# A change to a kernel

A Trainium2 kernel in raw Bass. Each change is traced through the code before it is run; then its result is given, and at the end why.

## The inputs

The reference program's inputs, by name, type and shape:

~~~text
L0_attn_x: float32 [16, 256, 256]
L0_attn_Wq_sem: float32 [256, 512]
L0_attn_Wk_sem: float32 [256, 128]
L0_attn_Wq_geo: float32 [256, 512]
L0_attn_Wk_geo: float32 [256, 128]
L0_attn_Wv: float32 [256, 256]
L0_attn_Wo: float32 [1024, 256]
L0_attn_logit_scale: float32 [16]
L0_ffn_w_router: float32 [256, 128]
L0_ffn_w_gate: float32 [256, 1024]
L0_ffn_w_up: float32 [256, 1024]
L0_ffn_w_down: float32 [128, 256]
L0_ffn_amplitudes: float32 [128, 8, 2]
L0_ffn_expert_scale: float32 [128]
L0_ffn_shared_w_gate: float32 [256, 256]
L0_ffn_shared_w_up: float32 [256, 256]
L0_ffn_shared_w_down: float32 [256, 256]
L0_c: float32 [16, 256]
L0_wmod: float32 [256, 1536]
~~~

## The kernel

This version passes the check below. Parts that the changes do not touch are left out, as marked.

~~~python
from contextlib import ExitStack
import concourse.bass as bass
from concourse import mybir
ALU = mybir.AluOpType
ACT = mybir.ActivationFunctionType
F32 = mybir.dt.float32
F32R = mybir.dt.float32r
BF16 = mybir.dt.bfloat16
X = mybir.AxisListType.X
P = 128
B, T, D = 16, 256, 256
NT = B * T // P
H, HKV, DH = 16, 4, 64
NP = 2
NK = P + NP
QC, KC, VC = H * DH, HKV * DH, HKV * DH
QKV = QC + KC + VC
NE, NB = 128, 8
NCH = 5
JH = H // HKV
Z_MAX, Z_ROW = 8, 14
LN_EPS, EPS = 1e-5, 1e-8
HIDE = -float(2 ** 30)
TAKEN = -3.0e38
C_ID = 0
C_COS1 = C_ID + P
C_SIN1 = C_COS1 + 32
C_COSL = C_SIN1 + 32
C_SINL = C_COSL + 32
C_ROT = C_SINL + 32
C_POOL0 = C_ROT + 64
C_POOL1 = C_POOL0 + 4
C_WS = C_POOL1 + 4
C_DI = C_WS + 64
C_DB = C_DI + 16
NTAB = C_DB + 8
A0, A1, A2, A3, AO, FM, FR = 0, 1, 2, 3, 4, 5, 6
def build(nc, x_in, wq_sem, wk_sem, wq_geo, wk_geo, wv, wo, logit_scale, w_router, w_gate, w_up,
          w_down, amplitudes, expert_scale, sw_gate, sw_up, sw_down, c_in, wmod, table, mask_in, out):
    gates_dram = nc.dram_tensor("gates", [B, 2, D], F32, kind="Internal").ap()
    rows_dram = nc.dram_tensor("rows", [3, B, D], F32, kind="Internal").ap()
    vw_dram = nc.dram_tensor("vw", [B, NP, H, D], F32, kind="Internal").ap()
    with ExitStack() as ctx:
        def sb(name, shape, dt=F32):
            return ctx.enter_context(nc.sbuf_tensor(name, shape, dt))
        def sem(name):
            return ctx.enter_context(nc.semaphore(name))
        ps = ctx.enter_context(nc.psum_tensor("ps", [P, 8, 512], F32))
        tab = sb("tab", [P, NTAB])
        ident = tab[:, C_ID:C_ID + P]
        rot_pool, pool1 = tab[:, C_ROT:C_ROT + 68], tab[:, C_POOL1:C_POOL1 + 4]
        x = sb("x", [P, NT, D])
        st = sb("st", [P, NT, 2])
        rs1 = sb("rs1", [P, NT])
        modT = sb("modT", [P, B, 8])
        wqkv_h = sb("wqkv_h", [P, 2, QKV], F32R)
        wqkv_l = sb("wqkv_l", [P, 2, QKV], F32R)
        wo_h = sb("wo_h", [P, 8, D], F32R)
        wo_l = sb("wo_l", [P, 8, D], F32R)
        wgu_h = sb("wgu_h", [P, 2, NCH, 512], F32R)
        wgu_l = sb("wgu_l", [P, 2, NCH, 512], F32R)
        wr_h = sb("wr_h", [P, 2, NE], F32R)
        wr_l = sb("wr_l", [P, 2, NE], F32R)
        wd_h = sb("wd_h", [P, 3, D], F32R)
        wd_l = sb("wd_l", [P, 3, D], F32R)
        mix = sb("mix", [P, NB])
        kpool = sb("kpool", [P, B, 2, NP])
        kpz_h = sb("kpz_h", [P, B, 2, 2, NP], F32R)
        kpz_l = sb("kpz_l", [P, B, 2, 2, NP], F32R)
        id16 = sb("id16", [P, P], BF16)
        mask16 = sb("mask16", [P, 2, NK], BF16)
        mhalf = sb("mhalf", [P, NT])
        probs = sb("probs", [P, H, NK])
        early = sb("early", [P, 1920])
        qk = early[:, 0:QC + KC].rearrange("p (h e) -> p h e", e=DH)
        rot1 = qk[:, :, 32:64]
        rot2 = early[:, 1280:1920].rearrange("p (h e) -> p h e", e=32)
        gate_a = sb("gate_a", [P, D])
        gate_f = sb("gate_f", [P, D])
        vwb = sb("vwb", [NP * H, D])
        mod_a = sb("mod_a", [P, 4])
        mod_f = sb("mod_f", [P, 4])
        xh = sb("xh", [P, D])
        hf = sb("hf", [P, 2, P])
        hh = sb("hh", [P, 2, P], F32R)
        hl = sb("hl", [P, 2, P], F32R)
        qT_h = sb("qT_h", [P, 8, P], F32R)
        qT_l = sb("qT_l", [P, 8, P], F32R)
        kT_h = sb("kT_h", [P, 2, 2, NK], F32R)
        kT_l = sb("kT_l", [P, 2, 2, NK], F32R)
        v_h = sb("v_h", [P, 2, 2, P], F32R)
        v_l = sb("v_l", [P, 2, 2, P], F32R)
        nmax = sb("nmax", [P, H])
        psums = sb("psums", [P, H])
        rinv = sb("rinv", [P, H])
        pT_h = sb("pT_h", [P, 2, 512], F32R)
        pT_l = sb("pT_l", [P, 2, 512], F32R)
        pp = sb("pp", [P, NP, H])
        ppT = sb("ppT", [NP * H, P])
        oT_h = sb("oT_h", [P, 8, P], F32R)
        oT_l = sb("oT_l", [P, 8, P], F32R)
        upd = sb("upd", [P, 2, D])
        first_upd = upd[:, 1, :]
        both = sb("both", [P, 2048])
        stage = [both[:, 1024 * i:1024 * i + 1024] for i in range(2)]
        th = [stage[0][:, 256 * i:256 * i + 256] for i in range(2)]
        act_g = [stage[0][:, 512 + 256 * i:768 + 256 * i] for i in range(2)]
        acc = stage[1][:, 0:256]
        mixed = [stage[1][:, 256 + 128 * i:384 + 128 * i] for i in range(2)]
        xh2 = stage[1][:, 512:768]
        hf2 = stage[1][:, 768:1024].rearrange("p (h n) -> p h n", h=2)
        prod = sb("prod", [P, 4, 256])
        shared2 = sb("shared", [P, 2, 256])
        shared = [shared2[:, u] for u in range(2)]
        bst = sb("bst", [P, 6])
        beat = sb("beat", [P, 2])
        leps = sb("leps", [P, 1])
        mv = sb("mv", [P, 2])
        veps = sb("veps", [P, 1])
        rs2 = sb("rs2", [P, 1])
        fh2, fl2 = sb("fh", [P, 2, 2, P], F32R), sb("fl", [P, 2, 2, P], F32R)
        fh, fl = [fh2[:, u] for u in range(2)], [fl2[:, u] for u in range(2)]
        lg = sb("lg", [P, NE])
        top8 = sb("top8", [P, 8])
        take = sb("take", [P, 8])
        nm = sb("nm", [P, 1])
        rest = sb("rest", [P, NE])
        ex = sb("ex", [P, NE])
        zsum = sb("zsum", [P, 1])
        s4 = sb("s4", [P, 1])
        den = sb("den", [P, 2])
        rn = sb("rn", [P, 1])
        coef = sb("coef", [P, NE])
        coefT = lg
        w8 = [sb(f"w8_{u}", [P, NB]) for u in range(2)]
        mT_h = sb("mT_h", [P, 3, P], F32R)
        mT_l = sb("mT_l", [P, 3, P], F32R)
        updf = sb("updf", [P, D])
        spare = probs[:].rearrange("p h k -> p (h k)")
        c_row = spare[0:B, 0:768].rearrange("p (a d) -> p a d", a=3)
        modrow = early[0:B, 0:6 * D]
# ... lines 142 to 147 left out
        amps = sb("amps", [P, 4])
        mask_f = upd[:].rearrange("p a d -> p (a d)")[:, 0:2 * NK]
        xh0 = [early[:, 512 * i:512 * i + 256] for i in range(2)]
        xh1 = [early[:, 512 * i + 256:512 * i + 512] for i in range(2)]
        mt = [early[:, 1024 + 136 * i:1160 + 136 * i].rearrange("p (h c) -> p h c", h=2) for i in range(2)]
        hpool = early[:, 1296:1424].rearrange("p (h r b) -> p h r b", h=2, r=4)
        hp_h, hp_l = [q[:, :, 64:64 + B].rearrange("p (h r) b -> p h r b", h=2) for q in (qT_h, qT_l)]
        ht = spare[:, 0:2048].rearrange("p (h c b i) -> p h c b i", h=2, c=4, b=B)
        ht_h = [oT_h[:].rearrange("p j n -> p (j n)"), oT_l[:].rearrange("p j n -> p (j n)")]
# ... lines 157 to 174 left out
        silu_a silu_row cT_ps cT_copied mod_ps modrow_done gate_fix modT_ps modT_done gates_st z_gate_ld
        lsc_exp lsc_done amp_d mix_done mask_done const_done q_scaled piece_hi piece_lo bn1 aggr1
        stats_done rs_var rs_done a_xh a_ps a_mt a_post ht_hi ht_lo a_kps a_diag a_spread a_kp_ps a_kp
        hp_hi hp_lo z_v_ps z_v_copied z_q_ps z_kp_ps z_chain z_exp z_row_ps z_rT z_rT_hi z_rT_lo z_vT_ps
        z_vT z_vT_hi z_vT_lo z_rows_ps z_rows z_rows_st z_vw_ps z_vw z_vw_st z_zero gate_a_ld gate_f_ld
        vw_ld row_ld xh_ready hT_ps hf_ready h_hi h_lo k_ps q_ps v_ps k_sem v_hi q_sem v_lo k_m q_m k_rot
        q_rot kT_ps qT_ps kpz kT_hi kT_lo qT_hi qT_lo s_ps nmax_ready exp_done rinv_ready p_ready pT_ps
        pT_hi pT_lo o_ps oT_hi_r oT_lo_r pp_ps ppT_ready y_ps upd_ready x_mid f_bn f_var f_veps f_rs f_xh
        f_hT_ps f_hf f_hi f_lo l_ps lg_ready top_ready nm_ready take_ready rest_ready ex_ready coef_ready
        den_ready rcp_ready cT2_ps cT2_ready w_ps w8_ready gu_ps th_ready ag_ready chunk_done mix_sum
        mixed_ready m_ps mT_hi_r mT_lo_r d_ps updf_ready x_done out_st""".split()
        S = {n: sem(n) for n in names}
        block = ctx.enter_context(nc.Block())
        def d_rows(ap):
            return ap.rearrange("(h p) n -> p h n", p=P)
        def halves(stg):
            return stg[:].rearrange("p (h n) -> p h n", h=2)
        wo_rows = wo.rearrange("(t s j e) n -> s t e j n", t=2, s=2, j=JH)
        PIECES = ["m0", "m1", "m2", "kv", "qs", "qg", "o0", "o1", "rd", "g0", "u0", "g1", "u1", "sh"]
        SPLIT = PIECES[3:]
        LOADS = {"kv": 3, "o0": 2, "o1": 2, "rd": 3, "sh": 2}
        def loads_to(i):
            return 16 * sum(LOADS.get(p, 1) for p in PIECES[i % 2:i + 1:2])
# ... lines 198 to 232 left out
        def beside(v):
            return v[:].rearrange("p t s (g e) -> p t (s g) e", e=DH)[:, :, 0:4:3, :]
        def real(n):
            return not isinstance(n, int) or 0 <= n < NT
        @block.sync
        def _(sp):
            sp.dma_start(c_row[:, 0, :], c_in).then_inc(S["c_ld"], 16)
            sp.dma_start(tab[:], table).then_inc(S["tab_ld"], 16)
            sp.dma_start(mask_f, mask_in).then_inc(S["mask_ld"], 16)
            sp.dma_start(lsc[:, 0, :], logit_scale.rearrange("(a h) -> a h", a=1).to_broadcast([P, H])
                         ).then_inc(S["small_ld"], 16)
# ... lines 244 to 277 left out
            def load_x(q):
                sp.dma_start(x[:, 8 * q:8 * q + 8, :], x_tiles[:, 8 * q:8 * q + 8, :]).then_inc(S[f"x_ld{q}"], 16)
# ... lines 280 to 299 left out
            def load_values(b):
                sp.dma_start(vwb[:], vw_dram[b].rearrange("k h n -> (k h) n")).then_inc(S["vw_ld"], 16)
            def load_updates(b):
                sp.dma_start(gate_a[:], gates_dram[b, 0:1, :].to_broadcast([P, D])).then_inc(S["gate_a_ld"], 16)
                for k, (lo, hi) in enumerate(((0, 63), (63, 127), (127, 128))):
                    sp.dma_start(first_upd[lo:hi], rows_dram[k, bass.ds(b, 1), :].to_broadcast([hi - lo, D])
                                 ).then_inc(S["row_ld"], 16)
            def load_gate_f(f):
                sp.dma_start(gate_f[:], gates_dram[f, 1:2, :].to_broadcast([P, D])).then_inc(S["gate_f_ld"], 16)
            def store(f):
                for u in range(2):
                    sp.wait_ge(S["x_done"], 2 * f + u + 2)
                    sp.dma_start(out[f, P * u:P * u + P, :], x[:, 2 * f + u, :]).then_inc(S["out_st"], 16)
# ... lines 313 to 333 left out
        def _(gp):
            gp.memset(leps[:], LN_EPS)
            gp.memset(mhalf[:], -0.5).then_inc(S["const_done"], 1)
            def inverse_std(q):
                c = slice(8 * q, 8 * q + 8)
                gp.wait_ge(S["stats_done"], 2 * q + 2)
                gp.tensor_scalar(rs1[:, c], st[:, c, 1], LN_EPS, None, ALU.add).then_inc(S["rs_var"], 1)
                gp.wait_ge(S["rs_var"], q + 1)
                gp.tensor_tensor(rs1[:, c], rs1[:, c], mhalf[:, c], ALU.pow).then_inc(S["rs_done"], 1)
# ... lines 343 to 362 left out
            def keys_and_queries(b):
                gp.wait_ge(S["k_m"], b + 1)
                gp.tensor_tensor(rot1[:, H:], rot1[:, H:], rot2[:, H:], ALU.add).then_inc(S["k_rot"], 1)
                gp.wait_ge(S["q_m"], b + 1)
                gp.tensor_tensor(rot1[:, 0:H], rot1[:, 0:H], rot2[:, 0:H], ALU.add).then_inc(S["q_rot"], 1)
            def normalise(b, t):
                gp.wait_ge(S["rinv_ready"], 2 * b + t + 1)
                scale = rinv[:, 8 * t:8 * t + 8].unsqueeze(2)
                gp.tensor_tensor(pp[:, :, 8 * t:8 * t + 8].rearrange("p k h -> p h k"),
                                 probs[:, 8 * t:8 * t + 8, P:NK], scale.to_broadcast([P, 8, NP]), ALU.mult)
                gp.tensor_tensor(probs[:, 8 * t:8 * t + 8, 0:P], probs[:, 8 * t:8 * t + 8, 0:P],
                                 scale.to_broadcast([P, 8, P]), ALU.mult).then_inc(S["p_ready"], 1)
            def ln2(n):
                gp.wait_ge(S["f_var"], n + 1)
                gp.tensor_tensor(veps[:], mv[:, 1:2], leps[:], ALU.add).then_inc(S["f_veps"], 1)
                gp.wait_ge(S["f_veps"], n + 1)
                gp.tensor_tensor(rs2[:], veps[:], mhalf[:, 0:1], ALU.pow).then_inc(S["f_rs"], 1)
            def mix_sum(n, u, k):
                gp.wait_ge(S["chunk_done"], NCH * n + k + 1 + 2)
                if k == 2:
                    if not (isinstance(n, int) and n == 0):
                        gp.wait_ge(S["mixed_ready"], n)
                    gp.tensor_tensor(acc, prod[:, 0, :], prod[:, 1, :], ALU.add).then_inc(S["mix_sum"], 1)
                else:
                    gp.wait_ge(S["mix_sum"], 3 * n + k - 2)
                    gp.tensor_tensor(acc, acc, prod[:, k - 1, :], ALU.add).then_inc(S["mix_sum"], 1)
                if k == 4:
                    gp.wait_ge(S["mix_sum"], 3 * n + 3)
# ... lines 391 to 423 left out
        def _(pe):
            def mm3(out_, lh, ll, rh, rl, start, stop, **kw):
                pe.matmul(out_, lh, rh, start=start, stop=False, **kw)
                pe.matmul(out_, lh, rl, start=False, stop=False, **kw)
                return pe.matmul(out_, ll, rh, start=False, stop=stop, **kw)
# ... lines 429 to 446 left out
            with pe.Fori(0, B // 2) as i:
                for p in range(2):
                    pe.wait_ge(S["a_xh"], 2 * i + p + 1)
                    for h in range(2):
                        o = ps[:, p, P * h:P * h + 68]
                        pe.matmul(o, xh0[p][:, P * h:P * h + P], rot_pool, start=True, stop=False,
                                  skip_group_check=True)
                        ins = pe.matmul(o[:, 64:68], xh1[p][:, P * h:P * h + P], pool1, start=False, stop=True,
                                        skip_group_check=True)
                    ins.then_inc(S["a_ps"], 1)
            pe.wait_ge(S["hp_lo"], 1)
            pe.wait_ge(S["piece_lo"], 3)
            for t in range(2):
                for h in range(2):
                    c = QC + P * t
                    mm3(ps[:, 4, 64 + 32 * t:96 + 32 * t], wqkv_h[:, h, c:c + P], wqkv_l[:, h, c:c + P],
                        hp_h[:, h, 0:2, :], hp_l[:, h, 0:2, :], h == 0, h == 1)
            for k, r in enumerate((3, 0, 1)):
                for h in range(2):
                    ins = mm3(ps[0:B, k // 2, 256 * (k % 2):256 * (k % 2) + 256], hp_h[:, h, r, :], hp_l[:, h, r, :],
                              wqkv_h[:, h, QC + KC:QKV], wqkv_l[:, h, QC + KC:QKV], h == 0, h == 1)
            ins.then_inc(S["z_v_ps"], 1)
            for t in range(2):
                for h in range(2):
                    ins = mm3(ps[0:B, 2 + t, :], hp_h[:, h, 2, :], hp_l[:, h, 2, :],
                              wqkv_h[:, h, 512 * t:512 * t + 512], wqkv_l[:, h, 512 * t:512 * t + 512],
                              h == 0, h == 1)
# ... lines 474 to 477 left out
            for a in range(2):
                for u in range(2):
                    for k in range(NP):
                        c = B * 16 * (NP * a + k) + P * u
                        for h in range(2):
                            ins = mm3(ps[:, 6 + a, P * (NP * u + k):P * (NP * u + k) + P], ht_h[h][:, c:c + P],
                                      ht_l[h][:, c:c + P], wk[0][:, h], wk[1][:, h], h == 0, h == 1)
            ins.then_inc(S["a_kps"], 1)
            def z_rows_T():
                pe.wait_ge(S["z_v_copied"], 1)
                for r in range(2):
                    for t in range(2):
                        ins = pe.transpose(ps[:, 6, 16 * (2 * r + t):16 * (2 * r + t) + 16],
                                           vrow[r][:, P * t:P * t + P], ident[0:B, 0:B])
                pe.wait_ge(S["z_chain"], Z_ROW)
                for j in range(8):
                    ins = pe.transpose(ps[:, 6, 64 + 16 * j:80 + 16 * j],
                                       tmpq[:, 2 * j:2 * j + 2, :], ident[0:B, 0:B])
                ins.then_inc(S["z_row_ps"], 1)
            def z_rows():
                pe.wait_ge(S["z_rT_lo"], 1)
                pe.wait_ge(S["z_vw"], 15)
                for j in range(8):
                    ins = mm3(ps[0:48, 7, 0:D], rT_h[:, j, :], rT_l[:, j, :], wo_h[:, j, :], wo_l[:, j, :],
                              j == 0, j == 7)
                ins.then_inc(S["z_rows_ps"], 1)
            def z_vw(p):
                j, s = p // 2, p % 2
                if p == 0:
                    pe.wait_ge(S["z_vT_lo"], 1)
                    pe.wait_ge(S["piece_lo"], 5)
                if p == 1:
                    pe.wait_ge(S["z_rT"], 1)
                if p >= 3:
                    pe.wait_ge(S["z_vw"], p - 2)
                r = slice(64 * s, 64 * s + 64)
                mm3(ps[0:NP * B, 5 + p % 3, 0:D], vT_h[r, j // 4, :], vT_l[r, j // 4, :], wo_h[r, j, :], wo_l[r, j, :],
                    True, True).then_inc(S["z_vw_ps"], 1)
            def to_features(b):
                pe.wait_ge(S["xh_ready"], b + 1)
                for h in range(2):
                    ins = pe.transpose(ps[:, A3, P * h:P * h + P], xh[:, P * h:P * h + P], ident)
                ins.then_inc(S["hT_ps"], 1)
            def project(b):
                pe.wait_ge(S["h_lo"], b + 1)
                if not (isinstance(b, int) and b == 0):
                    pe.wait_ge(S["exp_done"], 8 * b)
                for bank, lo, n in ((A2, QC, KC), (A0, 0, 512), (A1, 512, 512)):
                    for h in range(2):
                        ins = mm3(ps[:, bank, 0:n], hh[:, h, :], hl[:, h, :], wqkv_h[:, h, lo:lo + n],
                                  wqkv_l[:, h, lo:lo + n], h == 0, h == 1)
                    if bank == A2:
                        ins.then_inc(S["k_ps"], 1)
                ins.then_inc(S["q_ps"], 1)
            def project_v(b):
                if not (isinstance(b, int) and b == 0):
                    pe.wait_ge(S["pT_lo"], 4 * b)
                for h in range(2):
                    ins = mm3(ps[:, A3, 256:512], hh[:, h, :], hl[:, h, :], wqkv_h[:, h, QC + KC:QKV],
                              wqkv_l[:, h, QC + KC:QKV], h == 0, h == 1)
                ins.then_inc(S["v_ps"], 1)
            def keys_T(b):
                pe.wait_ge(S["k_rot"], b + 1)
                for t in range(2):
                    ins = pe.transpose(ps[:, A2, P * t:P * t + P], qk[:, H + 2 * t:H + 2 * t + 2, :], ident)
                ins.then_inc(S["kT_ps"], 1)
            def queries_T(b):
                pe.wait_ge(S["q_rot"], b + 1)
                for t in range(2):
                    for j in range(4):
                        p = 8 * t + 2 * j
                        ins = pe.transpose(ps[:, A0 + t, P * j:P * j + P], qk[:, p:p + 2, :], ident)
                    ins.then_inc(S["qT_ps"], 1)
            def scores(b, g):
                if g == 0:
                    pe.wait_ge(S["kT_lo"], b + 1)
                    pe.wait_ge(S["qT_lo"], 2 * b + 2)
                if g >= 3:
                    pe.wait_ge(S["exp_done"], 8 * b + g - 2)
                o = ps[:, A0 + g % 3, 0:2 * NK].rearrange("p (s k) -> p s k", k=NK)
                pe.matmul(o, id16[:], mask16[:], start=True, stop=False)
                mm3(o, qT_h[:, g, :], qT_l[:, g, :], kT_h[:, g // 4], kT_l[:, g // 4], False, True
                    ).then_inc(S["s_ps"], 1)
            def probs_T(b, t, s, more=True):
                n = 4 * b + 2 * t + s
                if s == 0:
                    pe.wait_ge(S["p_ready"], 2 * b + t + 1)
                if t == 0 and s == 0:
                    pe.wait_ge(S["v_lo"], b + 1)
                    if more:
                        pe.wait_ge(S["hf_ready"], b + 2)
                if t or s:
                    pe.wait_ge(S["pT_lo"], n)
                for j in range(4):
                    ins = pe.transpose(ps[:, A3, P * j:P * j + P], probs[:, 8 * t + 2 * j + s, 0:P], ident)
                ins.then_inc(S["pT_ps"], 1)
            def values(b, t):
                if t:
                    pe.wait_ge(S["oT_lo_r"], 2 * b + 1)
                for s in range(2):
                    pe.wait_ge(S["pT_lo"], 4 * b + 2 * t + s + 1)
                    ins = mm3(ps[:, AO, :], v_h[:, t, s, :], v_l[:, t, s, :], pT_h[:, s, :], pT_l[:, s, :],
                              s == 0, s == 1)
                ins.then_inc(S["o_ps"], 1)
            def pooled_T(b):
                pe.wait_ge(S["p_ready"], 2 * b + 2)
                pe.wait_ge(S["oT_lo_r"], 2 * b + 2)
                pe.transpose(ps[0:NP * H, AO, 256:384], pp[:].rearrange("p k h -> p (k h)"), ident
                             ).then_inc(S["pp_ps"], 1)
            def project_out(b):
                pe.wait_ge(S["oT_lo_r"], 2 * b + 2)
                pe.wait_ge(S["ppT_ready"], b + 1)
                pe.wait_ge(S["vw_ld"], 16 * b + 16)
                pe.matmul(ps[:, AO, 0:D], ppT[:], vwb[:], start=True, stop=False)
                for j in range(8):
                    ins = mm3(ps[:, AO, 0:D], oT_h[:, j, :], oT_l[:, j, :], wo_h[:, j, :], wo_l[:, j, :],
                              False, j == 7)
                ins.then_inc(S["y_ps"], 1)
            def f_features(n, u):
                pe.wait_ge(S["f_xh"], n + 1)
                if not (isinstance(n, int) and n == 0):
                    pe.wait_ge(S["w8_ready"], n)
                for h in range(2):
                    ins = pe.transpose(ps[:, FM, P * h:P * h + P], xh2[:, P * h:P * h + P], ident)
                ins.then_inc(S["f_hT_ps"], 1)
            def f_inner_T(n, u):
                pe.wait_ge(S["mixed_ready"], n + 1)
                if real(n + 2):
                    pe.wait_ge(S["f_hf"], n + 3)
                elif n == NT - 2:
                    pe.wait_ge(S["w8_ready"], NT)
                else:
                    pe.wait_ge(S["x_done"], NT)
                pe.transpose(ps[:, FM, 0:P], mixed[u], ident)
                for h in range(2):
                    ins = pe.transpose(ps[:, FM, P * (h + 1):P * (h + 2)], shared[u][:, P * h:P * h + P], ident)
                ins.then_inc(S["m_ps"], 1)
            def f_logits(n, u):
                pe.wait_ge(S["f_lo"], n + 1)
                if real(n - 2):
                    pe.wait_ge(S["mT_lo_r"], n - 1)
                for h in range(2):
                    ins = mm3(ps[:, FM, 256:384], fh[u][:, h, :], fl[u][:, h, :], wr_h[:, h, :], wr_l[:, h, :],
                              h == 0, h == 1)
                ins.then_inc(S["l_ps"], 1)
            def f_down(n):
                pe.wait_ge(S["mT_lo_r"], n + 1)
                if real(n + 2):
                    pe.wait_ge(S["top_ready"], n + 3)
                for k in range(3):
                    ins = mm3(ps[:, FM, 0:D], mT_h[:, k, :], mT_l[:, k, :], wd_h[:, k, :], wd_l[:, k, :],
                              k == 0, k == 2)
                ins.then_inc(S["d_ps"], 1)
            def f_coefT(n):
                pe.wait_ge(S["coef_ready"], n + 1)
                if real(n - 2):
                    pe.wait_ge(S["x_done"], n)
                pe.transpose(ps[:, FM, 384:512], coef[:], ident).then_inc(S["cT2_ps"], 1)
            def f_weights(n):
                pe.wait_ge(S["cT2_ready"], n + 1)
                pe.matmul(ps[:, FM, 0:NB], coefT[:], mix[:], start=True, stop=True).then_inc(S["w_ps"], 1)
            def f_chunk(n, u, k):
                bank = FR + (k + u) % 2
                pe.wait_ge(S["chunk_done"], NCH * n + k + 1)
                if k == 0:
                    pe.wait_ge(S["f_lo"], n + 1)
                for h in range(2):
                    ins = mm3(ps[:, bank, :], fh[u][:, h, :], fl[u][:, h, :], wgu_h[:, h, k, :],
                              wgu_l[:, h, k, :], h == 0, h == 1)
                ins.then_inc(S["gu_ps"], 1)
# ... lines 648 to 783 left out
            project_v(0)
            pe.wait_ge(S["mask_done"], 1)
            pe.wait_ge(S["z_zero"], 2)
            pe.wait_ge(S["mix_done"], 1)
# ... lines 788 to 793 left out
            body(B, False, False)
            body(B + 1, False, False)
        @block.scalar
        def _(act):
            act.wait_ge(S["small_ld"], 48)
            act.activation(lsc[:, 1, :], lsc[:, 0, :], ACT.Exp).then_inc(S["lsc_exp"], 1)
            act.wait_ge(S["c_ld"], 16)
            act.activation(c_row[:, 1, :], c_row[:, 0, :], ACT.Tanh, scale=0.5).then_inc(S["silu_t"], 1)
            for n in range(3):
                act.wait_ge(S["mod_ps"], n + 1)
                act.copy(modrow[:, 512 * n:512 * n + 512], ps[0:B, n, :]).then_inc(S["mod_ld"], 1)
            def split(i):
                name = SPLIT[i]
                if name in ("qs", "qg"):
                    act.wait_ge(S["q_scaled"], 1 + ("qs", "qg").index(name))
                else:
                    act.wait_ge(S[f"stage_ld{(i + 3) % 2}"], loads_to(i + 3))
                views = split_views(name, stage[(i + 3) % 2])
                for k, (src, hi, lo) in enumerate(views):
                    ins = act.copy(hi, src)
                    if k == len(views) - 1:
                        ins.then_inc(S["piece_hi"], 1)
# ... lines 816 to 820 left out
            def z_exp():
                act.wait_ge(S["z_chain"], Z_MAX)
                act.activation(sm127[:, 2:4, :], sm127[:, 0:2, :], ACT.Exp).then_inc(S["z_exp"], 1)
            def z_vw(p):
                act.wait_ge(S["z_vw_ps"], p + 1)
                if p == 8:
                    act.wait_ge(S["z_vw_st"], 32)
                act.copy(vws[:, p % 8, :], ps[0:NP * B, 5 + p % 3, 0:D]).then_inc(S["z_vw"], 1)
            def hidden(b):
                act.wait_ge(S["hT_ps"], b + 1)
                for h in range(2):
                    ins = act.activation(hf[:, h, :], ps[:, A3, P * h:P * h + P], ACT.Identity,
                                         bias=mod_a[:, 2 + h:3 + h], scale=mod_a[:, h:h + 1])
                ins.then_inc(S["hf_ready"], 1)
                act.wait_ge(S["hf_ready"], b + 1)
                act.copy(hh[:], hf[:]).then_inc(S["h_hi"], 1)
            def semantic_k(b):
                act.wait_ge(S["k_ps"], b + 1)
                act.copy(qk[:, H:, 0:32], ps[:, A2, 0:KC].rearrange("p (g e) -> p g e", e=DH)[:, :, 0:32]
                         ).then_inc(S["k_sem"], 1)
            def split_v(b):
                act.wait_ge(S["v_ps"], b + 1)
                act.copy(beside(v_h), ps[:, A3, 256:512].rearrange("p (t s e) -> p t s e", t=2, s=2)
                         ).then_inc(S["v_hi"], 1)
            def semantic_q(b):
                act.wait_ge(S["q_ps"], b + 1)
                act.copy(qk[:, 0:H, 0:32], ps[:, A0:A0 + 2, :].rearrange("p a (h e) -> p (a h) e", e=DH)[:, :, 0:32]
                         ).then_inc(S["q_sem"], 1)
            def split_k(b):
                act.wait_ge(S["kT_ps"], b + 1)
                for s in range(2):
                    r = slice(64 * s, 64 * s + 64)
                    ins = act.copy(kT_h[r, :, s, 0:P], ps[r, A2, 0:256].rearrange("p (t k) -> p t k", t=2))
                ins.then_inc(S["kT_hi"], 1)
            def split_q(b):
                for t in range(2):
                    act.wait_ge(S["qT_ps"], 2 * b + t + 1)
                    act.copy(qT_h[:, 4 * t:4 * t + 4, :], ps[:, A0 + t, :].rearrange("p (j k) -> p j k", j=4)
                             ).then_inc(S["qT_hi"], 1)
            def exps(b, g):
                act.wait_ge(S["nmax_ready"], 8 * b + g + 1)
                for s in range(2):
                    h = 2 * g + s
                    ins = act.activation(probs[:, h, :], ps[:, A0 + g % 3, NK * s:NK * s + NK], ACT.Exp,
                                         bias=nmax[:, h:h + 1], accum_out=psums[:, h:h + 1])
                ins.then_inc(S["exp_done"], 1)
            def split_probs(b, t, s):
                act.wait_ge(S["pT_ps"], 4 * b + 2 * t + s + 1)
                act.copy(pT_h[:, s, :], ps[:, A3, :]).then_inc(S["pT_hi"], 1)
            def split_out(b, t):
                act.wait_ge(S["o_ps"], 2 * b + t + 1)
                act.copy(oT_h[:, 4 * t:4 * t + 4, :], ps[:, AO, :].rearrange("p (j k) -> p j k", j=4)
                         ).then_inc(S["oT_hi_r"], 1)
            def pooled(b):
                act.wait_ge(S["pp_ps"], b + 1)
                act.copy(ppT[:], ps[0:NP * H, AO, 256:384]).then_inc(S["ppT_ready"], 1)
            def f_hidden(n, u):
                act.wait_ge(S["f_hT_ps"], n + 1)
                for h in range(2):
                    ins = act.activation(hf2[:, h, :], ps[:, FM, P * h:P * h + P], ACT.Identity,
                                         bias=mod_f[:, 2 + h:3 + h], scale=mod_f[:, h:h + 1])
                ins.then_inc(S["f_hf"], 1)
                act.wait_ge(S["f_hf"], n + 1)
                act.copy(fh[u][:], hf2).then_inc(S["f_hi"], 1)
            def f_route(n):
                act.wait_ge(S["nm_ready"], n + 1)
                act.activation(ex[:], lg[:], ACT.Exp, bias=nm[:, 0:1], accum_out=zsum[:]).then_inc(S["ex_ready"], 1)
            def f_coefT(n):
                act.wait_ge(S["cT2_ps"], n + 1)
                act.copy(coefT[:], ps[:, FM, 384:512]).then_inc(S["cT2_ready"], 1)
            def f_tanh(n, u, k):
                act.wait_ge(S["gu_ps"], NCH * n + k + 1)
                act.activation(th[(k + u) % 2], ps[:, FR + (k + u) % 2, 0:256], ACT.Tanh, scale=0.5
                               ).then_inc(S["th_ready"], 1)
            def f_inner(n):
                act.wait_ge(S["m_ps"], n + 1)
                act.copy(mT_h[:], ps[:, FM, 0:384].rearrange("p (k n) -> p k n", k=3)).then_inc(S["mT_hi_r"], 1)
# ... lines 898 to 1000 left out
            split_v(0)
            body(0, True, True)
            act.wait_ge(S["z_vw_st"], 64)
            body(1, True, True)
            with act.Fori(2, B - 1) as b:
                body(b, True, True)
            body(B - 1, True, False)
            body(B, False, False)
            body(B + 1, False, False)
        @block.vector
        def _(ve):
            cs1, sn1 = tab[:, C_COS1:C_COS1 + 32], tab[:, C_SIN1:C_SIN1 + 32]
            def carrier(s, value):
                ve.wait_ge(s, value)
                ve.tensor_copy(beat[:, 1:2], beat[:, 0:1])
            def over_heads(ap, n):
                return ap.unsqueeze(1).to_broadcast([ap.shape[0], n, ap.shape[1]])
            def rotate_products(m1, m2, src, cs, sn, n):
                ve.tensor_tensor(m1, src[:, :, 32:64], over_heads(cs, n), ALU.mult)
                ve.tensor_tensor(m2[:, :, 0:16], src[:, :, 48:64], over_heads(sn[:, 0:16], n), ALU.mult)
                return ve.tensor_tensor(m2[:, :, 16:32], src[:, :, 32:48], over_heads(sn[:, 16:32], n), ALU.mult)
            def statistics(q):
                ve.wait_ge(S[f"x_ld{q}"], 16)
                with ve.Fori(2 * q, 2 * q + 2) as i:
                    for u in range(4):
                        ins = ve.bn_stats(bst4[:, u, :], x[:, 4 * i + u, :])
                    ins.then_inc(S["bn1"], 1)
                    carrier(S["bn1"], i + 1)
                    for u in range(4):
                        ins = ve.bn_aggr(mv4[:, u, :], bst4[:, u, :])
                    ins.then_inc(S["aggr1"], 1)
                    ve.wait_ge(S["aggr1"], i + 1)
                    ve.tensor_scalar(st[:, bass.ds(4 * i, 4), :], mv4[:], 1.0, None, ALU.mult
                                     ).then_inc(S["stats_done"], 1)
            ve.wait_ge(S["silu_t"], 1)
            ve.scalar_tensor_tensor(c_row[:, 1, :], c_row[:, 1, :], 1.0, c_row[:, 0, :], ALU.add, ALU.mult
                                    ).then_inc(S["silu_a"], 1)
            ve.wait_ge(S["silu_a"], 1)
            ve.tensor_scalar(c_row[:, 2, :], c_row[:, 1, :], 0.5, None, ALU.mult).then_inc(S["silu_row"], 1)
            ve.wait_ge(S["cT_ps"], 1)
            ve.tensor_copy(cT[:], ps[:, AO, 0:32].rearrange("p (h b) -> p h b", h=2)).then_inc(S["cT_copied"], 1)
            ve.wait_ge(S["mask_ld"], 16)
            ve.tensor_copy(mask16[:], mask_f.rearrange("p (a k) -> p a k", a=2))
            ve.wait_ge(S["tab_ld"], 16)
            ve.tensor_copy(id16[:], ident).then_inc(S["mask_done"], 1)
            ve.memset(take[:], TAKEN)
            ve.memset(beat[:], 0.0)
            ve.memset(den[:], 0.0).then_inc(S["chunk_done"], 2)
            ve.memset(rn[:], 0.0).then_inc(S["x_done"], 1)
            ve.wait_ge(S["lsc_exp"], 1)
            ve.tensor_scalar(lsc[:, 0, :], lsc[:, 1, :], 32.0 ** -0.5, None, ALU.mult).then_inc(S["lsc_done"], 1)
            ve.wait_ge(S["small_ld"], 48)
            ve.tensor_tensor(amp[:], amp[:], amp[:], ALU.mult).then_inc(S["amp_d"], 1)
            ve.wait_ge(S["amp_d"], 1)
            ve.tensor_tensor(ampp[:], amp[:, :, 0], amp[:, :, 1], ALU.add).then_inc(S["amp_d"], 1)
            ve.wait_ge(S["amp_d"], 2)
            ve.tensor_reduce(amps[:, 0:1], ampp[:], X, ALU.add).then_inc(S["amp_d"], 1)
            ve.wait_ge(S["amp_d"], 3)
            ve.tensor_scalar(amps[:, 1:2], amps[:, 0:1], EPS, None, ALU.add).then_inc(S["amp_d"], 1)
            ve.wait_ge(S["amp_d"], 4)
            ve.reciprocal(amps[:, 3:4], amps[:, 1:2]).then_inc(S["amp_d"], 1)
            ve.wait_ge(S["amp_d"], 5)
            ve.tensor_scalar(mix[:], ampp[:], amps[:, 3:4], amps[:, 2:3], ALU.mult, ALU.mult
                             ).then_inc(S["mix_done"], 1)
            for q in range(2):
                statistics(q)
            ve.wait_ge(S["mod_ld"], 3)
            gates = modrow.rearrange("p (a k d) -> p a k d", a=2, k=3)[:, :, 2, :]
            ups = modrow.rearrange("p (a k d) -> p a k d", a=2, k=3)[:, :, 1, :]
            g_sign, g_neg = upd[0:B], prod[0:B, 0:2, :]
            ve.tensor_scalar(ups, ups, 1.0, None, ALU.add).then_inc(S["modrow_done"], 4)
            ve.wait_ge(S["mask_done"], 1)
            ve.tensor_scalar(g_sign, gates, 0.0, 2.0, ALU.is_ge, ALU.mult).then_inc(S["gate_fix"], 1)
            ve.wait_ge(S["gate_fix"], 1)
            ve.tensor_scalar(g_neg, gates, -1.0, None, ALU.mult).then_inc(S["gate_fix"], 1)
            ve.wait_ge(S["gate_fix"], 2)
            ve.tensor_tensor(gates, gates, g_neg, ALU.max).then_inc(S["gate_fix"], 1)
            ve.wait_ge(S["gate_fix"], 3)
            ve.tensor_scalar(gates, gates, 0.25, None, ALU.max).then_inc(S["gate_fix"], 1)
            ve.wait_ge(S["gate_fix"], 4)
            ve.scalar_tensor_tensor(gates, g_sign, -1.0, gates, ALU.add, ALU.mult).then_inc(S["gate_fix"], 1)
            ve.wait_ge(S["modT_ps"], 1)
            ve.tensor_copy(modT[:], ps[:, AO, 32:160].rearrange("p (k b) -> p b k", k=8)).then_inc(S["modT_done"], 1)
# ... lines 1084 to 1087 left out
            ve.wait_ge(S["z_zero"], 1)
            for k in (kT_h, kT_l):
                for s in range(2):
                    r = slice(64 - 64 * s, 128 - 64 * s)
# ... lines 1092 to 1100 left out
            def first_norm(b, p):
                for u, dst in ((0, xh0[p]), (1, xh1[p])):
                    ins = ve.tensor_scalar(dst, x[:, 2 * b + u, :], st[:, 2 * b + u, 0:1],
                                           rs1[:, bass.ds(2 * b + u, 1)], ALU.subtract, ALU.mult)
                ins.then_inc(S["a_xh"], 1)
            def first_scaled(b, p):
                ve.wait_ge(S["a_ps"], b + 1)
                if not (isinstance(b, int) and b < 2):
                    ve.wait_ge(S["a_post"], b - 1)
                ve.tensor_tensor(mt[p], ps[:, p, 0:2 * P].rearrange("p (h c) -> p h c", h=2)[:, :, 0:68],
                                 modT[:, b, 0:2].unsqueeze(2).to_broadcast([P, 2, 68]), ALU.mult
                                 ).then_inc(S["a_mt"], 1)
            def first_shifted(b, p):
                ve.wait_ge(S["a_mt"], b + 1)
                for h in range(2):
                    shift = modT[:, b, 2 + h:3 + h]
                    ve.tensor_scalar(hpool[:, h, :, b], mt[p][:, h, 64:68], shift, None, ALU.add)
                    ins = ve.scalar_tensor_tensor(ht[:, h, :, b, :],
                                                  tab[:, C_WS:C_WS + 64].rearrange("p (c i) -> p c i", i=16), shift,
                                                  mt[p][:, h, 0:64].rearrange("p (c i) -> p c i", i=16),
                                                  ALU.mult, ALU.add)
                ins.then_inc(S["a_post"], 1)
# ... lines 1123 to 1143 left out
            def link(ins):
                z[0] += 1
                ins.then_inc(S["z_chain"], 1)
                ve.wait_ge(S["z_chain"], z[0])
            def z_scores(k):
                for t in range(2):
                    kk = kprow[:, k, P * t:P * t + P].unsqueeze(1).to_broadcast([B, 4, P])
                    q4 = q127[:, 8 * t:8 * t + 8, :].rearrange("p (j s) e -> p j (s e)", j=4)
                    d4 = dots[:, 8 * t:8 * t + 8, :].rearrange("p (j s) e -> p j (s e)", j=4)
                    ins = ve.tensor_tensor(d4, q4, kk, ALU.mult)
                link(ins)
                link(ve.tensor_reduce(s127[:, k, :], dots, X, ALU.add))
            def z_max():
                link(ve.tensor_tensor(sm127[:, 4, :], s127[:, 0, :], s127[:, 1, :], ALU.max))
                for k in range(NP):
                    ins = ve.tensor_tensor(sm127[:, k, :], s127[:, k, :], sm127[:, 4, :], ALU.subtract)
                link(ins)
                assert z[0] == Z_MAX
            def z_probs():
                ve.wait_ge(S["z_exp"], 1)
                link(ve.tensor_tensor(sm127[:, 4, :], sm127[:, 2, :], sm127[:, 3, :], ALU.add))
                link(ve.reciprocal(sm127[:, 5, :], sm127[:, 4, :]))
                for k in range(NP):
                    ins = ve.tensor_tensor(s127[:, k, :], sm127[:, 2 + k, :], sm127[:, 5, :], ALU.mult)
                link(ins)
            def z_weigh(k):
                for t in range(2):
                    dst = (dots, tmpq)[k][:, 8 * t:8 * t + 8, :].rearrange("p (j s) e -> p j s e", j=4)
                    vv = vrow[1 + k][:, P * t:P * t + P].rearrange("p (s e) -> p s e", s=2).unsqueeze(1)
                    pp = s127[:, k, 8 * t:8 * t + 8].rearrange("p (j s) -> p j s", j=4).unsqueeze(3)
                    ins = ve.tensor_tensor(dst, vv.to_broadcast([B, 4, 2, DH]), pp.to_broadcast([B, 4, 2, DH]),
                                           ALU.mult)
                link(ins)
            def z_row():
                link(ve.tensor_tensor(tmpq, tmpq, dots, ALU.add))
                assert z[0] == Z_ROW
            def z_split():
# ... lines 1181 to 1193 left out
            def z_rows():
                ve.wait_ge(S["z_rows_ps"], 1)
                ve.wait_ge(S["z_gate_ld"], 48)
                ve.tensor_tensor(rows_sb, ps[0:48, 7, 0:D], gate_a[0:48], ALU.mult).then_inc(S["z_rows"], 1)
            def normed(b):
                ve.tensor_scalar(mod_a[:], modT[:, b, 0:4], 1.0, None, ALU.mult)
                ve.tensor_scalar(xh[:], x[:, 2 * b + 1, :], st[:, 2 * b + 1, 0:1], rs1[:, bass.ds(2 * b + 1, 1)],
                                 ALU.subtract, ALU.mult).then_inc(S["xh_ready"], 1)
            def split_h(b):
                ve.wait_ge(S["h_hi"], b + 1)
                ve.tensor_tensor(hl[:], hf[:], hh[:].bitcast(F32), ALU.subtract).then_inc(S["h_lo"], 1)
            def rotate_k(b):
                ve.wait_ge(S["k_sem"], b + 1)
                rotate_products(rot1[:, H:], rot2[:, H:], ps[:, A2, 0:KC].rearrange("p (g e) -> p g e", e=DH),
                                cs1, sn1, HKV).then_inc(S["k_m"], 1)
            def split_v(b):
                ve.wait_ge(S["v_hi"], b + 1)
                ve.tensor_tensor(beside(v_l), ps[:, A3, 256:512].rearrange("p (t s e) -> p t s e", t=2, s=2),
                                 beside(v_h).bitcast(F32), ALU.subtract).then_inc(S["v_lo"], 1)
            def rotate_q(b):
                ve.wait_ge(S["q_sem"], b + 1)
                rotate_products(rot1[:, 0:H], rot2[:, 0:H],
                                ps[:, A0:A0 + 2, :].rearrange("p a (h e) -> p (a h) e", e=DH),
                                cs1, sn1, H).then_inc(S["q_m"], 1)
            def split_k(b):
                ve.wait_ge(S["kT_hi"], b + 1)
                for s in range(2):
                    r = slice(64 * s, 64 * s + 64)
                    ins = ve.tensor_tensor(kT_l[r, :, s, 0:P], ps[r, A2, 0:256].rearrange("p (t k) -> p t k", t=2),
                                           kT_h[r, :, s, 0:P].bitcast(F32), ALU.subtract)
                ve.tensor_scalar(kT_h[:, :, :, P:NK], kpz_h[:, b], 1.0, None, ALU.mult)
                ve.tensor_scalar(kT_l[:, :, :, P:NK], kpz_l[:, b], 1.0, None, ALU.mult).then_inc(S["kT_lo"], 1)
            def split_q(b):
                for t in range(2):
                    ve.wait_ge(S["qT_hi"], 2 * b + t + 1)
                    ve.tensor_tensor(qT_l[:, 4 * t:4 * t + 4, :], ps[:, A0 + t, :].rearrange("p (j k) -> p j k", j=4),
                                     qT_h[:, 4 * t:4 * t + 4, :].bitcast(F32), ALU.subtract
                                     ).then_inc(S["qT_lo"], 1)
            def maxima(b, g):
                ve.wait_ge(S["s_ps"], 8 * b + g + 1)
                ve.tensor_reduce(nmax[:, 2 * g:2 * g + 2],
                                 ps[:, A0 + g % 3, 0:2 * NK].rearrange("p (s k) -> p s k", k=NK), X, ALU.max,
                                 negate=True).then_inc(S["nmax_ready"], 1)
            def inverse_sums(b, t):
                ve.wait_ge(S["exp_done"], 8 * b + 4 * t + 4)
                ve.reciprocal(rinv[:, 8 * t:8 * t + 8], psums[:, 8 * t:8 * t + 8]).then_inc(S["rinv_ready"], 1)
            def split_probs(b, t, s):
                ve.wait_ge(S["pT_hi"], 4 * b + 2 * t + s + 1)
                ve.tensor_tensor(pT_l[:, s, :], ps[:, A3, :], pT_h[:, s, :].bitcast(F32), ALU.subtract
                                 ).then_inc(S["pT_lo"], 1)
            def split_out(b, t):
                ve.wait_ge(S["oT_hi_r"], 2 * b + t + 1)
                ve.tensor_tensor(oT_l[:, 4 * t:4 * t + 4, :], ps[:, AO, :].rearrange("p (j k) -> p j k", j=4),
                                 oT_h[:, 4 * t:4 * t + 4, :].bitcast(F32), ALU.subtract
                                 ).then_inc(S["oT_lo_r"], 1)
            def add_first(b):
                ve.wait_ge(S["row_ld"], 48 * b + 48)
                ve.tensor_tensor(x[:, 2 * b, :], x[:, 2 * b, :], first_upd, ALU.add)
            def add_attention(b):
                ve.wait_ge(S["gate_a_ld"], 16 * b + 16)
                ve.wait_ge(S["y_ps"], b + 1)
                ve.tensor_tensor(upd[:, 0, :], ps[:, AO, 0:D], gate_a[:], ALU.mult).then_inc(S["upd_ready"], 1)
                ve.wait_ge(S["upd_ready"], b + 1)
                ve.tensor_tensor(x[:, 2 * b + 1, :], x[:, 2 * b + 1, :], upd[:, 0, :], ALU.add
                                 ).then_inc(S["x_mid"], 1)
            def f_norm(n, f, u):
                if u == 0:
                    ve.wait_ge(S["x_mid"], f + 1)
                    ve.tensor_scalar(mod_f[:], modT[:, f, 4:8], 1.0, None, ALU.mult)
                ve.bn_stats(bst[:], x[:, n, :]).then_inc(S["f_bn"], 1)
                carrier(S["f_bn"], n + 1)
                ve.bn_aggr(mv[:], bst[:]).then_inc(S["f_var"], 1)
                ve.wait_ge(S["f_rs"], n + 1)
                ve.wait_ge(S["f_var"], n + 1)
                ve.tensor_scalar(xh2, x[:, n, :], mv[:, 0:1], rs2[:, 0:1], ALU.subtract, ALU.mult
                                 ).then_inc(S["f_xh"], 1)
            def f_split(n, u):
                ve.wait_ge(S["f_hi"], n + 1)
                ve.tensor_tensor(fl[u][:], hf2, fh[u][:].bitcast(F32), ALU.subtract).then_inc(S["f_lo"], 1)
            def f_top4(n):
                ve.wait_ge(S["l_ps"], n + 1)
                ve.tensor_copy(lg[:], ps[:, FM, 256:384]).then_inc(S["lg_ready"], 1)
                ve.max(top8[:], ps[:, FM, 256:384]).then_inc(S["top_ready"], 1)
                ve.wait_ge(S["top_ready"], n + 1)
                ve.tensor_copy(take[:, 0:4], top8[:, 0:4]).then_inc(S["take_ready"], 1)
                ve.wait_ge(S["take_ready"], n + 1)
                ve.tensor_scalar(nm[:], top8[:, 0:1], -1.0, None, ALU.mult).then_inc(S["nm_ready"], 1)
                ve.match_replace(rest[:], take[:], lg[:], TAKEN).then_inc(S["rest_ready"], 1)
            def f_coefficients(n):
                ve.wait_ge(S["rest_ready"], n + 1)
                ve.wait_ge(S["ex_ready"], n + 1)
                ve.scalar_tensor_tensor(coef[:], rest[:], 0.999 * TAKEN, ex[:], ALU.is_le, ALU.mult,
                                        accum_out=s4[:]).then_inc(S["coef_ready"], 1)
                ve.wait_ge(S["coef_ready"], n + 1)
                ve.scalar_tensor_tensor(den[:, 0:1], zsum[:], EPS, s4[:], ALU.mult, ALU.add
                                        ).then_inc(S["den_ready"], 1)
                ve.wait_ge(S["den_ready"], n + 1)
                ve.reciprocal(den[:, 1:2], den[:, 0:1]).then_inc(S["rcp_ready"], 1)
                ve.wait_ge(S["rcp_ready"], n + 1)
            def f_weights(n, u):
                ve.wait_ge(S["w_ps"], n + 1)
                ve.tensor_scalar(w8[u][:], ps[:, FM, 0:NB], den[:, 1:2], 0.5, ALU.mult, ALU.mult
                                 ).then_inc(S["w8_ready"], 1)
            def f_chunk(n, u, k):
                r = (k + u) % 2
                ve.wait_ge(S["th_ready"], NCH * n + k + 1)
                bank = ps[:, FR + r, :]
                ve.scalar_tensor_tensor(act_g[r], th[r], 1.0, bank[:, 0:256], ALU.add, ALU.mult
                                        ).then_inc(S["ag_ready"], 1)
                ve.wait_ge(S["ag_ready"], NCH * n + k + 1)
# ... lines 1304 to 1309 left out
                if not (isinstance(n, int) and n == 0):
                    ve.wait_ge(S["mix_sum"], 3 * n - 3 + max(1, k - 1))
                for i in range(2):
                    ins = ve.scalar_tensor_tensor(prod[:, k - 1, P * i:P * i + P], act_g[r][:, P * i:P * i + P],
# ... lines 1314 to 1316 left out
            def f_inner(n):
                ve.wait_ge(S["mT_hi_r"], n + 1)
                ve.tensor_tensor(mT_l[:], ps[:, FM, 0:384].rearrange("p (k n) -> p k n", k=3),
                                 mT_h[:].bitcast(F32), ALU.subtract).then_inc(S["mT_lo_r"], 1)
            def f_add(n, f, u):
                ve.wait_ge(S["d_ps"], n + 1)
                if u == 0:
                    ve.wait_ge(S["gate_f_ld"], 16 * f + 16)
                ve.tensor_tensor(updf[:], ps[:, FM, 0:D], gate_f[:], ALU.mult).then_inc(S["updf_ready"], 1)
                ve.wait_ge(S["updf_ready"], n + 1)
                ve.tensor_tensor(x[:, n, :], x[:, n, :], updf[:], ALU.add).then_inc(S["x_done"], 1)
            def body(b, back, front):
                m0, m1, m2 = 2 * b - 3, 2 * b - 2, 2 * b - 1
# ... lines 1330 to 1504 left out
_INS = ['L0_attn_x', 'L0_attn_Wq_sem', 'L0_attn_Wk_sem', 'L0_attn_Wq_geo', 'L0_attn_Wk_geo', 'L0_attn_Wv',
# ... lines 1506 to 1513 left out
    def rotary(pos, c, s):
        ang = (pos.astype(np.float32)[:, None] * freq).astype(np.float32)
        tab[:, c:c + 32] = np.concatenate([np.cos(ang), np.cos(ang)], 1)
        tab[:, s:s + 32] = np.concatenate([-np.sin(ang), np.sin(ang)], 1)
# ... lines 1518 to 1536 left out
def kernel(**inputs):
# ... lines 1538 to 1544 left out
    for name, a in named:
        arrays[f"in_{name}_dram"] = a
        args.append(nc.dram_tensor(f"in_{name}_dram", a.shape, mybir.dt.from_np(a.dtype), kind="ExternalInput").ap())
    args.append(nc.dram_tensor("out_0_dram", (B, T, D), F32, kind="ExternalOutput").ap())
# ... lines 1549 to 1552 left out
~~~

## The check

Each version is built for the chip and then run in the instruction-level simulator with its race detector on. The run must end, and the outputs must be finite and agree with the reference within bounds. A version can fail by a data race, a semaphore race, a deadlock, NaN or inf, wrong values, a read of memory that it has not written, or a refusal by the build. The simulator fills memory that was never written with NaN and refuses most reads of bytes that still belong to an earlier tile.

## Change 1, to the kernel above

~~~diff
--- before.py
+++ after.py
@@ -22,6 +22,7 @@
 LN_EPS, EPS = 1e-5, 1e-8
 HIDE = -float(2 ** 30)
 TAKEN = -3.0e38
+BIG = 3.0e38
 C_ID = 0
 C_COS1 = C_ID + P
 C_SIN1 = C_COS1 + 32
@@ -67,8 +68,7 @@
         kpool = sb("kpool", [P, B, 2, NP])
         kpz_h = sb("kpz_h", [P, B, 2, 2, NP], F32R)
         kpz_l = sb("kpz_l", [P, B, 2, 2, NP], F32R)
-        id16 = sb("id16", [P, P], BF16)
-        mask16 = sb("mask16", [P, 2, NK], BF16)
+        hide = sb("hide", [P, NK])
         mhalf = sb("mhalf", [P, NT])
         probs = sb("probs", [P, H, NK])
         early = sb("early", [P, 1920])
@@ -521,7 +521,7 @@
             def project(b):
                 pe.wait_ge(S["h_lo"], b + 1)
                 if not (isinstance(b, int) and b == 0):
-                    pe.wait_ge(S["exp_done"], 8 * b)
+                    pe.wait_ge(S["nmax_ready"], 8 * b)
                 for bank, lo, n in ((A2, QC, KC), (A0, 0, 512), (A1, 512, 512)):
                     for h in range(2):
                         ins = mm3(ps[:, bank, 0:n], hh[:, h, :], hl[:, h, :], wqkv_h[:, h, lo:lo + n],
@@ -553,10 +553,9 @@
                     pe.wait_ge(S["kT_lo"], b + 1)
                     pe.wait_ge(S["qT_lo"], 2 * b + 2)
                 if g >= 3:
-                    pe.wait_ge(S["exp_done"], 8 * b + g - 2)
+                    pe.wait_ge(S["nmax_ready"], 8 * b + g - 2)
                 o = ps[:, A0 + g % 3, 0:2 * NK].rearrange("p (s k) -> p s k", k=NK)
-                pe.matmul(o, id16[:], mask16[:], start=True, stop=False)
-                mm3(o, qT_h[:, g, :], qT_l[:, g, :], kT_h[:, g // 4], kT_l[:, g // 4], False, True
+                mm3(o, qT_h[:, g, :], qT_l[:, g, :], kT_h[:, g // 4], kT_l[:, g // 4], True, True
                     ).then_inc(S["s_ps"], 1)
             def probs_T(b, t, s, more=True):
                 n = 4 * b + 2 * t + s
@@ -861,8 +860,8 @@
                 act.wait_ge(S["nmax_ready"], 8 * b + g + 1)
                 for s in range(2):
                     h = 2 * g + s
-                    ins = act.activation(probs[:, h, :], ps[:, A0 + g % 3, NK * s:NK * s + NK], ACT.Exp,
-                                         bias=nmax[:, h:h + 1], accum_out=psums[:, h:h + 1])
+                    ins = act.activation(probs[:, h, :], probs[:, h, :], ACT.Exp, bias=nmax[:, h:h + 1],
+                                         scale=-1.0, accum_out=psums[:, h:h + 1])
                 ins.then_inc(S["exp_done"], 1)
             def split_probs(b, t, s):
                 act.wait_ge(S["pT_ps"], 4 * b + 2 * t + s + 1)
@@ -1040,9 +1039,8 @@
             ve.wait_ge(S["cT_ps"], 1)
             ve.tensor_copy(cT[:], ps[:, AO, 0:32].rearrange("p (h b) -> p h b", h=2)).then_inc(S["cT_copied"], 1)
             ve.wait_ge(S["mask_ld"], 16)
-            ve.tensor_copy(mask16[:], mask_f.rearrange("p (a k) -> p a k", a=2))
+            ve.tensor_copy(hide[:], mask_f[:, 0:NK]).then_inc(S["mask_done"], 1)
             ve.wait_ge(S["tab_ld"], 16)
-            ve.tensor_copy(id16[:], ident).then_inc(S["mask_done"], 1)
             ve.memset(take[:], TAKEN)
             ve.memset(beat[:], 0.0)
             ve.memset(den[:], 0.0).then_inc(S["chunk_done"], 2)
@@ -1230,10 +1228,12 @@
                                      qT_h[:, 4 * t:4 * t + 4, :].bitcast(F32), ALU.subtract
                                      ).then_inc(S["qT_lo"], 1)
             def maxima(b, g):
-                ve.wait_ge(S["s_ps"], 8 * b + g + 1)
-                ve.tensor_reduce(nmax[:, 2 * g:2 * g + 2],
-                                 ps[:, A0 + g % 3, 0:2 * NK].rearrange("p (s k) -> p s k", k=NK), X, ALU.max,
-                                 negate=True).then_inc(S["nmax_ready"], 1)
+                carrier(S["s_ps"], 8 * b + g + 1)
+                for s in range(2):
+                    h = 2 * g + s
+                    ins = ve.tensor_tensor_reduce(probs[:, h, :], ps[:, A0 + g % 3, NK * s:NK * s + NK], hide[:],
+                                                  -1.0, BIG, ALU.add, ALU.min, accum_out=nmax[:, h:h + 1])
+                ins.then_inc(S["nmax_ready"], 1)
             def inverse_sums(b, t):
                 ve.wait_ge(S["exp_done"], 8 * b + 4 * t + 4)
                 ve.reciprocal(rinv[:, 8 * t:8 * t + 8], psums[:, 8 * t:8 * t + 8]).then_inc(S["rinv_ready"], 1)
~~~

### Trace

1. The hunks in order.
   - `BIG = 3.0e38`: a new constant.
   - `id16` (bf16 [128,128]) and `mask16` (bf16 [128,2,130]) go; `hide` (fp32 [128,130]) comes.
   - `project`: the wait `exp_done >= 8*b` becomes `nmax_ready >= 8*b`. Banks A2, A0, A1.
   - `scores`: the wait for g >= 3 becomes `nmax_ready >= 8*b+g-2`; the mask matmul goes; `mm3` now starts the group.
   - `exps` (ScalarE): the input is `probs[:, h, :]` in place, with `scale=-1.0`.
   - Setup: `hide` is copied from `mask_f[:, 0:NK]` and carries `mask_done`; the id16 copy goes.
   - `maxima` (VectorE): `carrier` on `s_ps`, then two `tensor_tensor_reduce` writing `probs[:, h, :]` and `nmax[:, h]`.

2. Constant and space. Per partition, `id16` took 256 bytes and `mask16` 2*130*2 = 520; `hide` takes 130*4 = 520. The total falls by 256 bytes, so no sum is needed. The printed uses of both removed names are in the removed lines.

3. Who writes `hide` before its first read? `ve.tensor_copy(hide[:], mask_f[:, 0:NK]).then_inc(S["mask_done"], 1)` follows `mask_ld >= 16`. VectorE itself later executes `ve.wait_ge(S["mask_done"], 1)` ahead of the `g_sign` write into `upd`, whose bytes are `mask_f`. That wait closes both the later read of `hide` and the overwrite of `mask_f`. The array has 2*130 columns, one half per head of a pair; the host lines that fill it are left out. A causal mask does not depend on the head, so the first half should serve both.

4. Did `mask_done` also stand for the table load? It formerly came after `tab_ld`. PE waits for it before the body, where it needed id16 and mask16, both now gone. VectorE keeps its own `ve.wait_ge(S["tab_ld"], 16)`. PE uses `rot_pool`, a slice of `tab`, in its `a_xh` loop, well before that `mask_done` wait, so its order after the table load must come from elsewhere, likely from lines left out (429 to 446 are not printed). Nothing printed depends on the lost link.

5. Arithmetic. For a score s and mask m the new instruction gives probs = -(s+m), and min from 3.0e38 gives nmax = -max(s+m). ScalarE then computes exp(-1*probs + nmax) = exp(s+m-max), as before. With m = -2^30 the hidden entry is about +2^30, below 3.0e38; its exponent argument is about -2^30 and yields 0. No infinity arises. The argument order (scale, start value, op0, op1) is read from the call; -1.0 and BIG fit those roles, the other order would be senseless.

6. Operands of the new instruction. in0 is `ps[:, A0+g%3, 130*s:130*s+130]`, in1 is SBUF `hide`. The Trainium skill allows VectorE at most one tensor input from PSUM; here there is one. Both start at partition 0 and are fp32. Outputs are SBUF. The wait sits on `carrier`, whose copy precedes in the same queue, the form already used before `bn_aggr`. `beat` is only touched by VectorE.

7. Accumulation flags. `mm3(..., True, True)` makes the first matmul start=True over 260 columns of one bank, and the two that follow accumulate. The bank is opened by nothing else at that point, so the cleared bits harm no other group.

8. PSUM reuse. Is a bank rewritten while read? The only reader of the score banks is now `maxima`. g=3 reuses A0 and waits `nmax_ready >= 8b+1`, which is `maxima(b,0)`; g=5 waits 8b+3, `maxima(b,2)`; g=7 waits 8b+5, `maxima(b,4)`, the last user of bank 1. The increment is on the second reduce of each pair, and the VectorE queue is strict FIFO by the skill. For b=1, `project` waits 8, so all eight readers of batch 0 are done before A2, A0, A1 are written. The g=0,1,2 cases still wait `kT_lo` and `qT_lo`. No bank conflict.

9. `nmax` as a write-after-read. Formerly `project(b)` waited `exp_done >= 8b`, so ScalarE had read all of `nmax` before `maxima(b,0)`. What holds that now? `inverse_sums(b-1,1)` on VectorE waits `exp_done >= 8(b-1)+8 = 8b`. With b=1: it waits 8, the last exp of batch 0. There is a second chain: `probs_T(b-1,1,0)` on PE waits `p_ready >= 2b`, raised after `rinv_ready`, hence after the same exps. Either is enough if it precedes the next batch's maxima. The order inside `body` is left out; the running version already needed batch b-1's probs consumed before batch b's scores produced new ones.

10. `probs` now gets its first write from VectorE, one stage earlier. Could `maxima(b,g)` overwrite bytes still being transposed or normalised for b-1? `split_probs(b-1,1,1)` on VectorE waits `pT_hi >= 4b`, which follows `pT_ps`, which follows the last transpose out of probs. The transposes waited `p_ready`, so Pool is done too, including the `pp` read queued ahead of the incrementing multiply. Also, matmuls complete in program order by the skill, so `s_ps` covers earlier transposes on PE. Mirror waits exist on ScalarE, so the old writer held no stronger printed order.

11. Within one batch: `normalise(b,0)` handles heads 0 to 7 while `maxima(b,4..7)` writes heads 8 to 15: disjoint. ScalarE's in-place exp for heads 2g, 2g+1 waits `nmax_ready >= 8b+g+1`, raised by the second reduce, so both rows are written. `psums` for batch b is rewritten only after `nmax_ready`, which VectorE raises after its own earlier `inverse_sums` read.

12. First trip: `probs` is also `spare`, holding `c_row`, `ht` and others. PE reads are covered by `s_ps`; ScalarE's read of `ht` precedes `ht_lo`, and `z_exp` is waited by VectorE in `z_probs`. Some aliases are in lines left out. `vws` has 8*256 = 2048 columns, the width of `both`, and the ScalarE wait `z_vw_st >= 64` before body(1) fits that buffer, though its declaration is not printed.

13. Deadlock: each replaced wait is met earlier in the chain than the old one (`nmax_ready` precedes `exp_done`), and `maxima` gains no new dependency. `nmax_ready` still rises once per g, by VectorE only, so its counts are unambiguous.

14. Weighing. The riskiest access is the VectorE write of `probs` and `nmax` without the old `exp_done` wait on PE; `ve.wait_ge(S["exp_done"], 8 * b + 4 * t + 4)` and the `pT_hi` wait in `split_probs` close it. Remaining doubt is the hidden body order and the spare aliases. A pass is expected.

Verdict before the run: it passes the check (chance of passing: 80 in 100).

### Result

The version failed with a data race.

~~~text
RaceCondition: Single-core race (core 0)
WRITE(beat) without proper synchronization with prior op WRITE(beat) which is DVE instruction #297, but this WRITE is only synchronized with DVE instructions through #296.
Prior Instruction I-3150 : DVE TensorCopy wait:S[s_ps]>=2 out=[dt.float32@beat_set+1:[[2, 128], [1, 1]]] in=[dt.float32@beat_set:[[2, 128], [1, 1]]] 
Current Instruction I-3154 : DVE TensorCopy wait:S[s_ps]>=3 out=[dt.float32@beat_set+1:[[2, 128], [1, 1]]] in=[dt.float32@beat_set:[[2, 128], [1, 1]]] 
~~~

## Trying a fix

The message names two VectorE copies into `beat` column 1: the prior one waits `s_ps>=2`, the current one `s_ps>=3`. With b=0 these are the `carrier` calls of `maxima(0,1)` and `maxima(0,2)`. The prior copy is DVE instruction #297, while the current one is ordered only through #296. `scores` waits for `nmax_ready` only when g >= 3, so the third `s_ps` increment proves nothing about the carrier of g=1, and queue order is no completion. The changed line `carrier(S["s_ps"], 8 * b + g + 1)` brought this in. Even at g >= 3 the count `8*b+g-2` trails by two carriers. A repair needs a completion wait between successive carriers. `nmax_ready` at `8*b+g` supplies it, because the reduces follow the carrier. At g=0, `project` supplies it for later batches. The older printed carriers, in `statistics` and `f_norm`, already have such waits.

~~~diff
--- before.py
+++ after.py
@@ -1229,4 +1229,6 @@
                                      ).then_inc(S["qT_lo"], 1)
             def maxima(b, g):
+                if g:
+                    ve.wait_ge(S["nmax_ready"], 8 * b + g)
                 carrier(S["s_ps"], 8 * b + g + 1)
                 for s in range(2):
~~~

For g from 1 to 7 the new wait covers the preceding carrier and both its reduces. For g=0 the chain through `project` does so. The wait counts increments already queued on VectorE, so it cannot deadlock, and it adds no space. The remaining risk lies in what the early stop hid: `probs` columns beyond the first heads may alias setup buffers in left-out lines, and later batches or the mask half may disagree. A pass is likelier than not. Chance of passing: 77 in 100.

The patched version passed the check.

The run confirms that the wait on `nmax_ready` removes the race and that no second fault shows in the check; the patched version was not run on a chip. The patch keeps the whole change but adds more order than needed: for g from 1 to 7 the next `carrier` waits for both preceding reduces as well as the earlier copy. A wider `beat` with a separate column per g would avoid that, since `project` already orders the batches. So the try's sentence that a repair needs a completion wait between successive carriers holds only while they share one column. Its sentence that `project` covers g=0 holds for later batches only; in batch 0 the printed earlier carriers, in `statistics`, are each followed by VectorE's own wait on `aggr1`.

## Why change 1 failed

VectorE's queue does not count as synchronization for two writes to the same bytes; that rule comes from the message, and it fits the Trainium skill's warning that the DRAIN is no data-visibility fence, although the cases measured there are reads after writes. Before the change `maxima` wrote no `beat`, and `bn1` or `f_bn` came from VectorE's own later `bn_stats`.

On a chip the racing writes look harmless: both copy the 0.0 of column 0, and no printed line reads column 1. Not run.

The trace in hindsight. Step 6 went wrong. It accepted "The wait sits on `carrier`, whose copy precedes in the same queue, the form already used before `bn_aggr`" and closed with "`beat` is only touched by VectorE". It assumed that two writes on one engine need no ordering and that the old use carries over. The printed code shows the difference: `carrier(S["f_bn"], n + 1)` waits on VectorE's own increment, while `carrier(S["s_ps"], 8 * b + g + 1)` waits on PE. Step 13 compared the replaced waits for deadlock, but no step followed `s_ps` back to VectorE's last copy. Step 14 then named the writes of `probs` and `nmax` as the riskiest access and left `beat` out.

Step 8's phrase that `maxima` is the only reader of the score banks holds only for the scores: the same banks are also read for projections and transposes. Its counts are right, and the failure is not there.

To carry over. When a scratch-writing helper on VectorE is reused with another semaphore, check that its wait, followed back through the engine that raises the semaphore, or some other wait or an explicit drain ahead of the write, covers the previous write to the same bytes; VectorE's queue alone is not enough for the race check.
